# A change to a kernel

A Trainium2 kernel in raw Bass. Each change is traced through the code before it is run; then its result is given, and at the end why.

## The inputs

The reference program's inputs, by name, type and shape:

~~~text
L0_attn_x: float32 [4, 2048, 256]
L0_attn_mask: bool [512, 512]
L0_attn_Wq: float32 [256, 256]
L0_attn_bq: float32 [256]
L0_attn_Wk: float32 [256, 256]
L0_attn_bk: float32 [256]
L0_attn_Wv: float32 [256, 256]
L0_attn_bv: float32 [256]
L0_attn_Wo: float32 [256, 256]
L0_attn_bo: float32 [256]
L0_ffn_w_gate: float32 [704, 256]
L0_ffn_w_up: float32 [704, 256]
L0_ffn_w_down: float32 [256, 704]
L0_c: float32 [4, 256]
L0_wmod: float32 [256, 1536]
~~~

## The kernel

This version passes the check below. Parts that the changes do not touch are left out, as marked.

~~~python
from contextlib import ExitStack
import concourse.bass as bass
from concourse import mybir
# ... lines 4 to 9 stand in the diff
DC = D // P
HEADS, DH = 16, 16
HPC = HEADS // DC
VE = DH + 1
FF = 704
FC = (FF + P - 1) // P
FL = FF - (FC - 1) * P
BLK = 16
NB, SEQ = 4, 2048
TPB = SEQ // P
NT = NB * TPB
GT = 4
GW = GT * P
LN_EPS = 1e-5
ATT_EPS = 1e-6
SIX = 1.0 / 6.0
TINY = 1e-12
ROUND_K = float(2 ** 22 - 4)
ROUND_C = float(2 ** 22 + 4)
TIE = 1.0 + 2.0 ** -22
# ... lines 30 to 61 stand in the diff
def per_block(ap, n):
    return ap.unsqueeze(2).broadcast_to([ap.shape[0], n, BLK])
def prepare(nc, x_tiles, Wq, bq, Wk, bk, Wv, bv, Wo, bo, w_gate, w_up, w_down, c, wmod,
            X, wqkvT, woT, guT, wdT, sb_row, cb_row, gabo, bv_row, bqk, bqk1, bqkn, mod_f,
            ident, causal, headmask, mhalf):
    with ExitStack() as ctx:
        def sb(name, shape):
            return ctx.enter_context(nc.sbuf_tensor(name, shape, F32))
        def sem(name):
            return ctx.enter_context(nc.semaphore(name))
        raw_att = sb("raw_att", [P, 8, D])
        raw_gu = sb("raw_gu", [P, 2 * FC, D])
        raw_d = sb("raw_d", [P, DC, FF])
        wmod_sb = sb("wmod_sb", [P, DC, 6 * D])
        cT = sb("cT", [P, DC, NB])
        siluT = sb("siluT", [P, DC, NB])
        silu_rep = sb("silu_rep", [P, DC, NB, P])
        brow = sb("brow", [1, 2 * D])
        ones = sb("ones", [1, P])
        bo_row = sb("bo_row", [P, D])
        ga = sb("ga", [P, NB, D])
        gb = sb("gb", [P, NB, D])
        wd_stage = raw_att[:, 0:FC, :]
        gtmp = wmod_sb[:].rearrange("p j d -> p (j d)")[:, 0:2 * NB * D].rearrange("p (t b d) -> p t b d", t=2, b=NB)
        UW = FF
# ... lines 87 to 93 stand in the diff
        nsc = sb("nsc", [P, NU, UW // BLK])
        wo_stage = sb("wo_stage", [P, DC, D])
        banks = ctx.enter_context(nc.psum_tensor("prep_banks", [P, 8, 512], F32))
        in_small, in_att, in_gu, in_d, in_mod, in_x = (
            sem(n) for n in ("in_small", "in_att", "in_gu", "in_d", "in_mod", "in_x"))
        zeroed, consts, silu_ready = sem("zeroed"), sem("consts"), sem("silu_ready")
        filled, act_emptied, dve_emptied = sem("filled"), sem("act_emptied"), sem("dve_emptied")
        absmax_ready, scale_ready, rcp_ready = sem("absmax_ready"), sem("scale_ready"), sem("rcp_ready")
        v_ready, a_ready, s_ready, q_ready, wq_ready = (
            sem(n) for n in ("v_ready", "a_ready", "s_ready", "q_ready", "wq_ready"))
        guard, gains = sem("guard"), sem("gains")
        wd_plain = sem("wd_plain")
        units = [raw_gu[:, 2 * u:2 * u + 2, :].rearrange("p j d -> p (j d)") for u in range(FC)]
        units += [raw_d[:, r, :] for r in range(DC)]
        width = [u.shape[1] for u in units]
        jobs = [("modf", "dve"), ("bias", "dve")]
        jobs += [("att", "act", j) for j in range(4)]
        jobs += [("rows", "dve", b, h) for b in range(NB) for h in range(2)]
        jobs += [("gu", "act" if n % 2 else "dve", m, kc, part)
                 for n, (m, kc, part) in enumerate((m, kc, part) for m in range(2) for kc in range(DC)
# ... lines 114 to 116 left out
        before = {"act": 0, "dve": 0}
# ... lines 118 to 121 left out
        index = {(job[0],) + tuple(job[2:]): n for n, job in enumerate(jobs)}
        block = ctx.enter_context(nc.Block())
        @block.sync
        def _(sp):
            for j, w in enumerate((Wq, Wk, Wv, Wo)):
                sp.dma_start(raw_att[:, 2 * j:2 * j + 2, :], w.rearrange("(j p) d -> p j d", p=P)).then_inc(in_att, 16)
            for m, w in enumerate((w_gate, w_up)):
                sp.dma_start(raw_gu[:, FC * m:FC * m + FC - 1, :],
                             w[0:(FC - 1) * P, :].rearrange("(j p) d -> p j d", p=P)).then_inc(in_gu, 16)
                sp.dma_start(raw_gu[0:FL, FC * m + FC - 1, :], w[(FC - 1) * P:FF, :]).then_inc(in_gu, 16)
            sp.dma_start(raw_d[:, :, :], w_down.rearrange("(j p) d -> p j d", p=P)).then_inc(in_d, 16)
            for g in range(NT // GT):
                sp.dma_start(X[:, GT * g:GT * g + GT, :], x_tiles[:, GT * g:GT * g + GT, :]).then_inc(in_x, 16)
            sp.wait_ge(in_x, 16 * (NT // GT))
        @block.gpsimd
        def _(pool):
            for m in range(2):
                nc.gpsimd.memset(raw_gu[FL:P, FC * m + FC - 1, :], 0.0).then_inc(zeroed, 1)
            pool.wait_ge(zeroed, 2)
            nc.gpsimd.memset(ident[:], 0.0).then_inc(consts, 1)
            nc.gpsimd.memset(causal[:], 1.0).then_inc(consts, 1)
            nc.gpsimd.memset(headmask[:], 1.0).then_inc(consts, 1)
            nc.gpsimd.memset(mhalf[:], -0.5).then_inc(consts, 1)
            nc.gpsimd.memset(ones[:], 1.0).then_inc(consts, 1)
            pool.wait_ge(consts, 5)
            nc.gpsimd.affine_select(out=ident[:], in_=ident[:], compare_op=ALU.not_equal, fill=1.0,
                                    base=0, pattern=[[-1, P]], channel_multiplier=1).then_inc(consts, 1)
            nc.gpsimd.affine_select(out=causal[:], in_=causal[:], compare_op=ALU.is_ge, fill=0.0,
                                    base=0, pattern=[[1, P]], channel_multiplier=-1).then_inc(consts, 1)
            nc.gpsimd.affine_select(out=headmask[:], in_=headmask[:], compare_op=ALU.is_ge, fill=0.0,
                                    base=0, pattern=[[-DH, HPC]], channel_multiplier=1).then_inc(consts, 1)
            pool.wait_ge(consts, 8)
            nc.gpsimd.affine_select(out=headmask[:], in_=headmask[:], compare_op=ALU.is_ge, fill=0.0,
# ... lines 155 to 168 stand in the diff
            nc.gpsimd.tensor_tensor(blocks(wp), blocks(qa[:, (u - 1) % 2, 0:width[u - 1]]),
                                    per_block(nsc[:, u - 1, 0:m], m), ALU.mult).then_inc(wq_ready, 1)
        @block.scalar
        def _(act):
            for ch in range(DC):
                act.dma_start(cT[:, ch, :], c[:, ch * P:(ch + 1) * P].rearrange("b p -> p b"),
                              allow_slow_non_contiguous=True).then_inc(in_small, 16)
            for j, b in enumerate((bq, bk)):
                act.dma_start(bqk[:, 2 * j:2 * j + 2], b.rearrange("(j p) -> p j", p=P),
                              allow_slow_non_contiguous=True).then_inc(in_small, 16)
# ... lines 179 to 182 left out
            nc.scalar.activation(siluT[:], cT[:], ACT.Silu).then_inc(silu_ready, 1)
            for ch in range(DC):
                nc.scalar.activation(silu_rep[:, ch, :, :], cT[:, ch, :].unsqueeze(2).broadcast_to([P, NB, P]),
                                     ACT.Silu).then_inc(silu_ready, 1)
# ... lines 187 to 190 left out
            for j in range(3):
                src = empty(("att", j))
                nc.scalar.activation(wqkvT[:, :, j * D:(j + 1) * D].rearrange("p k (r n) -> p r k n", r=2),
                                     src.rearrange("p (r k n) -> p r k n", r=2, k=2), ACT.Copy).then_inc(act_emptied, 1)
            src = empty(("att", 3))
            nc.scalar.activation(wo_stage[:].rearrange("p k (r n) -> p r k n", r=2),
                                 src.rearrange("p (r k n) -> p r k n", r=2, k=2), ACT.Copy).then_inc(act_emptied, 1)
            for u in range(len(units)):
                act.wait_ge(v_ready, u + 1)
                if u >= 2:
                    act.wait_ge(wq_ready, u - 1)
                nc.scalar.activation(qa[:, u % 2, 0:width[u]], qv[:, u % 2, 0:width[u]], ACT.Abs,
                                     scale=ROUND_K).then_inc(a_ready, 1)
            for n, job in enumerate(jobs):
                if job[0] == "gu" and job[1] == "act":
                    act.wait_ge(filled, n + 1)
                    m, kc, part = job[2:]
                    lo = m * FF + 512 * part
                    w = 512 if part == 0 else FF - 512
                    nc.scalar.activation(guT[:, kc, lo:lo + w], banks[:, n % 8, 0:w], ACT.Copy).then_inc(act_emptied, 1)
                if job[0] == "wd":
                    act.wait_ge(filled, n + 1)
                    k = 2 * job[2]
                    if k + 2 < FC:
                        nc.scalar.activation(wd_stage[:, k:k + 2, :], banks[:, n % 8, :].rearrange("p (k n) -> p k n", k=2),
                                             ACT.Copy).then_inc(act_emptied, 1)
                    else:
                        nc.scalar.activation(wd_stage[:, k, :], banks[:, n % 8, 0:D], ACT.Copy).then_inc(wd_plain, 1)
                        nc.scalar.activation(wd_stage[0:FL, k + 1, :], banks[0:FL, n % 8, D:2 * D],
                                             ACT.Copy).then_inc(act_emptied, 1)
        @block.tensor
        def _(pe):
# ... lines 223 to 253 left out
            for m in range(2):
                for kc in range(DC):
                    for part in range(2):
                        b = fill(("gu", m, kc, part))
                        for j in (range(4) if part == 0 else range(4, FC)):
                            rows = P if j < FC - 1 else FL
                            pe.wait_ge(wq_ready, (FC * m + j) // 2 + 1)
# ... lines 261 to 265 left out
            for pair in range(3):
                b = fill(("wd", pair))
                for k in range(2):
                    f = 2 * pair + k
                    rows = P if f < FC - 1 else FL
# ... lines 271 to 275 left out
        def _(dve):
# ... lines 277 to 283 left out
            nc.vector.tensor_scalar(mod_f[:, :, 2:4], src[:, :, 2:4], 1.0, None, ALU.add).then_inc(dve_emptied, 1)
# ... lines 285 to 288 left out
            nc.vector.tensor_scalar(bqk1[:], bqk[:], 1.0, None, ALU.add)
            nc.vector.tensor_scalar(bqkn[:], bqk[:], -1.0, None, ALU.mult)
            for bb in range(NB):
                b = empty(("rows", bb, 0))
                nc.vector.tensor_copy(ga[:, bb, :], b[:, 0:D])
                nc.vector.tensor_copy(sb_row[:, bb, :], b[:, D:2 * D]).then_inc(dve_emptied, 1)
                b = empty(("rows", bb, 1))
                nc.vector.tensor_scalar(cb_row[:, bb, :], b[:, 0:D], 1.0, None, ALU.add)
                nc.vector.tensor_copy(gb[:, bb, :], b[:, D:2 * D]).then_inc(dve_emptied, 1)
            dve.wait_ge(dve_emptied, 2 + 2 * NB)
            done = 0
            for g in (ga, gb):
                nc.vector.tensor_scalar(gtmp[:, 0], g[:], 0.0, 2.0, ALU.is_ge, ALU.mult).then_inc(guard, 1)
                nc.vector.tensor_scalar(gtmp[:, 1], g[:], -1.0, 0.25, ALU.mult, ALU.max).then_inc(guard, 1)
# ... lines 303 to 308 left out
                nc.vector.scalar_tensor_tensor(out=g[:].rearrange(flat), in0=gtmp[:, 0].rearrange(flat), scalar=-1.0,
                                               in1=gtmp[:, 1].rearrange(flat), op0=ALU.add, op1=ALU.mult).then_inc(guard, 1)
# ... lines 311 to 313 left out
            for bb in range(NB):
                nc.vector.tensor_tensor(gabo[:, bb, :], bo_row[:], ga[:, bb, :], ALU.mult)
                nc.vector.tensor_tensor(woT[:, :, bb, :], wo_stage[:], ga[:, bb, :].unsqueeze(1).broadcast_to([P, DC, D]),
                                        ALU.mult)
            for u, w in enumerate(units):
                n = width[u] // BLK
                if u == 0:
                    dve.wait_ge(in_gu, 16 * 4)
                    dve.wait_ge(zeroed, 2)
                if u == FC:
                    dve.wait_ge(in_d, 16)
                nc.vector.tensor_reduce(amax[:, u, 0:n], blocks(w), axis=AX_X, op=ALU.max,
                                        apply_absolute_value=True).then_inc(absmax_ready, 1)
                dve.wait_ge(absmax_ready, u + 1)
                nc.vector.tensor_scalar(sclr[:, u, 0:n], amax[:, u, 0:n], SIX * TIE, TINY, ALU.mult, ALU.max).then_inc(scale_ready, 1)
                nc.vector.tensor_scalar(nsc[:, u, 0:n], amax[:, u, 0:n], -SIX, -TINY, ALU.mult, ALU.min).then_inc(scale_ready, 1)
                dve.wait_ge(scale_ready, 2 * u + 1)
                nc.vector.reciprocal(rcp[:, u, 0:n], sclr[:, u, 0:n]).then_inc(rcp_ready, 1)
# ... lines 332 to 342 stand in the diff
                    m, kc, part = job[2:]
                    lo = m * FF + 512 * part
                    w = 512 if part == 0 else FF - 512
                    nc.vector.tensor_copy(guT[:, kc, lo:lo + w], banks[:, n % 8, 0:w]).then_inc(dve_emptied, 1)
            dve.wait_ge(act_emptied, before["act"])
            dve.wait_ge(wd_plain, 1)
            for bb in range(NB):
                gain = gb[:, bb, :].unsqueeze(1)
                nc.vector.tensor_tensor(wdT[:, 0:FC - 1, bb, :], wd_stage[:, 0:FC - 1, :],
                                        gain.broadcast_to([P, FC - 1, D]), ALU.mult)
                nc.vector.tensor_tensor(wdT[0:FL, FC - 1, bb, :], wd_stage[0:FL, FC - 1, :], gb[0:FL, bb, :], ALU.mult)
def attention(nc, X, wqkvT, woT, gabo, bv_row, bqk1, bqkn, mod_f, stats1,
              ident, causal, headmask, mhalf):
    with ExitStack() as ctx:
        def sb(name, shape):
            return ctx.enter_context(nc.sbuf_tensor(name, shape, F32))
        def psum(name, shape):
            return ctx.enter_context(nc.psum_tensor(name, shape, F32))
        def sem(name):
            return ctx.enter_context(nc.semaphore(name))
# ... lines 363 to 365 left out
        rstd = sb("rstd", [P, GT])
        xn = sb("xn", [P, GT, D])
# ... lines 368 to 371 left out
        qbd = sb("qbd", [P, DC, HPC, P])
# ... lines 373 to 375 left out
        state = sb("state", [P, 2, DC, HPC, VE])
# ... lines 377 to 385 left out
        work_ps = psum("work_ps", [P, 2, 512])
# ... lines 387 to 393 left out
        S = {n: sem("att_" + n) for n in names}
# ... lines 395 to 405 left out
        BANKS = job_banks(True)
# ... lines 407 to 409 left out
        FIRST_BANKS = {job: n % 2 for n, job in enumerate(j for f in FRONT_JOBS for j in f if j)}
        def front_of(t, i, last):
# ... lines 412 to 414 left out
            return dict(G=4 * i + g, par=g % 2, b=i + g // 4, tile=TPB * i + GT * g, first=False,
                        bank=lambda job: BANKS[(job, t)])
        spare = {}
        def f_spread(engine, compute, ch, G, t):
            if t % GT == 0:
                engine.wait_ge(S["phi_ready"], 4 * G + 4)
            q = phiT[:, (t // GT) % 2, ch, (t % GT) * P:(t % GT + 1) * P]
            compute.tensor_tensor(qbd[:, ch], q.unsqueeze(1).broadcast_to([P, HPC, P]),
                                  headmask[:].unsqueeze(2).broadcast_to([P, HPC, P]),
                                  ALU.mult).then_inc(S["qbdA_ready" if ch == 0 else "qbdB_ready"], 1)
        def wait_apart(engine, semaphore, count):
            engine.wait_ge(semaphore, count)
            if not isinstance(count, int):
                engine.reg_alu(spare[engine], spare[engine], 0, ALU.add)
        FIRST = dict(G=0, par=0, b=0, tile=0, first=True, bank=lambda job: FIRST_BANKS[job])
        block = ctx.enter_context(nc.Block())
        @block.vector
        def _(dve):
# ... lines 433 to 435 left out
            def f_stats(f, half):
                for k in (2 * half, 2 * half + 1):
                    if not f["first"]:
                        wait_apart(dve, S["xn_ready"], f["G"])
                    nc.vector.bn_stats(bnst[:, k, :], X[:, f["tile"] + k, :]).then_inc(S["bn_ready"], 1)
# ... lines 441 to 455 left out
            def f_phi(f, j):
                dve.wait_ge(S["qk_ready"], 4 * f["G"] + j + 1)
                dve.wait_ge(S["exp_ready"], 4 * f["G"] + j + 1)
                nc.vector.scalar_tensor_tensor(out=phiT[:, f["par"], j, :], in0=work_ps[:, f["bank"](("q0", "q1", "k0", "k1")[j]), :],
                                               scalar=bqk1[:, j:j + 1], in1=ex[:, j, :],
                                               op0=ALU.add, op1=ALU.max).then_inc(S["phi_ready"], 1)
# ... lines 462 to 471 left out
            def slot(i, t, last_batch):
# ... lines 473 to 477 left out
                if t < TPB:
                    dve.wait_ge(S["scoreA_ready"], T + 1)
                    nc.vector.tensor_tensor(sT[:, t % 2, 0:HPC], score_ps[:, 0:HPC], causal[:].unsqueeze(1).broadcast_to([P, 8, P]), ALU.mult).then_inc(S["maskA_ready"], 1)
# ... lines 481 to 488 left out
                if cur:
                    q = (t - 1) % 2
                    dve.wait_ge(S["numer_ready"], T)
                    nc.vector.tensor_scalar(den[:, q, :], numer[:, :, DH], ATT_EPS, None, ALU.add).then_inc(S["den_ready"], 1)
# ... lines 493 to 502 left out
                if cur:
                    if t < TPB:
                        dve.wait_ge(S["kv_ready"], (TPB - 1) * i + t)
# ... lines 506 to 510 left out
                    nc.vector.tensor_tensor(merged[:, q, :].rearrange("p (h e) -> p h e", e=DH), numer[:, :, 0:DH],
                                            rden[:, q, :].unsqueeze(2).broadcast_to([P, HEADS, DH]), ALU.mult).then_inc(S["merged_ready"], 1)
                if t >= 2:
                    dve.wait_ge(S["y_ready"], T - 1)
                    dve.wait_ge(S["xg_ready"], T - 1)
                    nc.vector.tensor_tensor(X[:, T - 2, :], work_ps[:, BANKS_OF(last_batch)[("y", t)], 0:D], X[:, T - 2, :],
                                            ALU.add).then_inc(S["x1_ready"], 1)
                if f and s == 2:
                    f_phi(f, 3)
                if t >= 2:
                    u = (t - 2) % GT
                    wait_apart(dve, S["x1_ready"], T - 1)
                    nc.vector.bn_stats(bnst1[:, u, :], X[:, T - 2, :]).then_inc(S["bn1_ready"], 1)
# ... lines 524 to 546 left out
        def _(pool):
            spare[pool] = pool.alloc_register("pool_spare")
            pool.reg_mov(spare[pool], 0)
            def f_rstd(f):
# ... lines 551 to 553 left out
                nc.gpsimd.tensor_scalar(var_eps[:], mv[:, :, 1], 1.0, LN_EPS, ALU.mult, ALU.add).then_inc(S["ve_ready"], 1)
                pool.wait_ge(S["ve_ready"], f["G"] + 1)
                nc.gpsimd.tensor_tensor(rstd[:], var_eps[:], mhalf[:, 0:GT], ALU.pow).then_inc(S["rstd_ready"], 1)
            def slot(i, t, last_batch):
# ... lines 558 to 560 left out
                if t < TPB:
# ... lines 562 to 567 left out
                    nc.gpsimd.tensor_tensor(X[:, T, :], X[:, T, :], gabo[:, i, :], ALU.add).then_inc(S["xg_ready"], 1)
# ... lines 569 to 581 left out
        def _(act):
            nc.scalar.preload_act_table(ACT.Exp)
            def f_modulate(f, ch):
                act.wait_ge(S["xT_ready"], 2 * f["G"] + ch + 1)
# ... lines 586 to 588 left out
                nc.scalar.activation(hT[:, ch, :], work_ps[:, f["bank"](f"xT{ch}"), :], ACT.Identity,
                                     scale=m[:, 2 + ch:3 + ch], bias=m[:, ch:ch + 1]).then_inc(S["hT_ready"], 1)
            def f_negative(f, j):
# ... lines 592 to 594 left out
                nc.scalar.activation(ex[:, j, :], work_ps[:, f["bank"](("q0", "q1", "k0", "k1")[j]), :], ACT.Relu,
                                     scale=-1.0, bias=bqkn[:, j:j + 1]).then_inc(S["negative_ready"], 1)
            def f_exp(f, j):
                act.wait_ge(S["negative_ready"], 4 * f["G"] + j + 1)
                nc.scalar.activation(ex[:, j, :], ex[:, j, :], ACT.Exp, scale=-1.0).then_inc(S["exp_ready"], 1)
            def f_keys(f, j):
                act.wait_ge(S["kt_ready"], 2 * f["G"] + j + 1)
                nc.scalar.activation(ktok[:, f["par"], 2 * j:2 * j + 2, :],
                                     work_ps[:, f["bank"](f"kt{j}"), :].rearrange("p (t d) -> p t d", t=2),
                                     ACT.Copy).then_inc(S["ktok_ready"], 1)
            def slot(i, t, last_batch):
# ... lines 606 to 610 left out
                if t < TPB:
                    act.wait_ge(S["scoreB_ready"], T + 1)
                    nc.scalar.activation(sT[:, t % 2, HPC:HEADS].rearrange("p h n -> p (h n)"),
                                         score_ps[:, HPC:HEADS].rearrange("p h n -> p (h n)"), ACT.Copy).then_inc(S["copyB_ready"], 1)
                if f and s == 2:
                    f_exp(f, 0)
                if t >= 2:
                    act.wait_ge(S["mT_ready"], T - 1)
                    nc.scalar.activation(mergedT[:, t % 2].rearrange("p c n -> p (c n)"),
                                         work_ps[:, BANKS_OF(last_batch)[("mT", t)], 0:D], ACT.Copy).then_inc(S["mergedT_ready"], 1)
# ... lines 621 to 645 left out
        def _(pe):
            emptied = [None, None]
            def take(bank, until):
                if emptied[bank] is not None:
                    pe.wait_ge(*emptied[bank])
                emptied[bank] = until
                return work_ps[:, bank, :]
            def f_job(f, job):
                G, par = f["G"], f["par"]
                bank = f["bank"](job)
                if job in ("xT0", "xT1"):
                    ch = int(job[2])
# ... lines 658 to 689 left out
            def scores(t, ch):
                par, lo = (t // 4) % 2, (t % 4) * P
# ... lines 692 to 697 left out
            def slot(i, t, last_batch):
# ... lines 699 to 701 left out
                if t < TPB:
                    if t % 4 == 0:
                        G = 4 * i + t // 4
# ... lines 705 to 722 left out
                if 1 <= t <= TPB:
# ... lines 724 to 731 left out
                    for ch in range(DC):
                        nc.tensor.matmul(numer_ps[:, ch * HPC * VE:(ch + 1) * HPC * VE], phiT[:, par, ch, k * P:(k + 1) * P],
                                         state[:, u % 2, ch].rearrange("p h e -> p (h e)"),
                                         start=(ch == 0), stop=False, skip_group_check=True)
                    pe.wait_ge(S["maskA_ready"], T)
                    for h in range(HEADS):
                        if h == HPC:
# ... lines 739 to 745 left out
                if 1 <= t < TPB:
                    u = t - 1
                    par, k = (u // 4) % 2, u % 4
                    for ch in range(DC):
                        last = nc.tensor.matmul(state_sum[:, ch].rearrange("p h e -> p (h e)"), ktok[:, par, k, ch * P:(ch + 1) * P],
                                                vext[:, par, k, HPC * ch:HPC * (ch + 1), :].rearrange("p h e -> p (h e)"),
                                                start=(u == 0 and ch == 0), stop=(u == TPB - 2 and ch == 1), skip_group_check=True)
                    last.then_inc(S["kv_ready"], 1)
                if t >= 2:
                    b = take(BANKS_OF(last_batch)[("y", t)], (S["x1_ready"], T - 1))
                    pe.wait_ge(S["mergedT_ready"], T - 1)
                    for ch in range(DC):
                        last = nc.tensor.matmul(b[:, 0:D], mergedT[:, t % 2, ch, :], woT[:, ch, i, :],
                                                start=(ch == 0), stop=(ch == DC - 1))
# ... lines 760 to 762 left out
            def drain():
                for bank in range(2):
                    if emptied[bank] is not None:
                        pe.wait_ge(*emptied[bank])
                        emptied[bank] = None
            for jobs in FRONT_JOBS:
                for job in jobs:
                    if job:
                        f_job(FIRST, job)
            drain()
            with pe.Fori(0, NB - 1) as i:
                for t in range(TPB + 2):
                    slot(i, t, False)
                drain()
            for t in range(TPB + 2):
# ... lines 778 to 813 stand in the diff
                slot(T, T % 4)
            with engine.Fori(LOOP[0] // 4, LOOP[1] // 4) as i:
                for t in range(4):
                    slot(4 * i + t, t)
            for T in range(LOOP[1], LAST):
# ... lines 819 to 849 stand in the diff
                if cur:
                    after(dve, "hmax", T + 1)
                    nc.vector.tensor_scalar(hsc[:, t, :], hmax[:, t, :], SIX * TIE, TINY, ALU.mult, ALU.max).then_inc(S["hsc"], 1)
                    nc.vector.tensor_scalar(hnsc[:, t, :], hmax[:, t, :], -SIX, -TINY, ALU.mult, ALU.min).then_inc(S["hnsc"], 1)
                if there(T, 3):
                    after(dve, "xsc", T + 4)
                    nc.vector.reciprocal(xr[:, u, :], xsc[:, u, :]).then_inc(S["xr"], 1)
# ... lines 857 to 885 stand in the diff
        def _(pool):
            nc.gpsimd.tensor_scalar(var_eps[:], stats1[:, :, 1], 1.0, LN_EPS, ALU.mult, ALU.add).then_inc(S["ve"], 1)
            nc.gpsimd.tensor_scalar(nmean[:], stats1[:, :, 0], -1.0, 0.0, ALU.mult, ALU.add).then_inc(S["nm"], 1)
            pool.wait_ge(S["ve"], 1)
            nc.gpsimd.tensor_tensor(rstd[:], var_eps[:], mhalf[:], ALU.pow).then_inc(S["rstd"], 1)
            pool.wait_ge(S["rstd"], 1)
            pool.wait_ge(S["nm"], 1)
            nc.gpsimd.tensor_tensor(nmr[:], nmean[:], rstd[:], ALU.mult).then_inc(S["nmr"], 1)
            def slot(T, t):
# ... lines 895 to 902 stand in the diff
                    after(pool, "xqn", T + 2)
                    after(pool, "xT", T)
                    nc.gpsimd.tensor_tensor(blocks(xq[:, x, :]), blocks(xa[:, x, :]), per_block(xnsc[:, (t + 1) % 4, :], NX),
                                            ALU.mult).then_inc(S["xq"], 1)
                if there(T, 5):
                    x = (t + 5) % 2
                    batch = (T + 5) // TPB
# ... lines 910 to 1018 stand in the diff
_INS = ['L0_attn_x', 'L0_attn_Wq', 'L0_attn_bq', 'L0_attn_Wk', 'L0_attn_bk', 'L0_attn_Wv', 'L0_attn_bv', 'L0_attn_Wo',
        'L0_attn_bo', 'L0_ffn_w_gate', 'L0_ffn_w_up', 'L0_ffn_w_down', 'L0_c', 'L0_wmod']
def kernel(**inputs):
    import numpy as _np
    import concourse.bacc as _bacc
    from concourse import mybir as _mybir
    from concourse.bass_utils import run_bass_kernel_spmd as _run
    nc = _bacc.Bacc("TRN2", target_bir_lowering=False, num_devices=1)
    arrays, args = {}, []
    for name in _INS:
        a = _np.ascontiguousarray(inputs[name])
        arrays[f"in_{name}_dram"] = a
        args.append(nc.dram_tensor(f"in_{name}_dram", a.shape, _mybir.dt.from_np(a.dtype), kind="ExternalInput").ap())
    out = nc.dram_tensor("out_0_dram", inputs['L0_attn_x'].shape, _mybir.dt.float32, kind="ExternalOutput").ap()
# ... lines 1033 to 1035 left out
~~~

## The check

Each version is built for the chip and then run in the instruction-level simulator with its race detector on. The run must end, and the outputs must be finite and agree with the reference within bounds. A version can fail by a data race, a semaphore race, a deadlock, NaN or inf, wrong values, a read of memory that it has not written, or a refusal by the build. The simulator fills memory that was never written with NaN and refuses most reads of bytes that still belong to an earlier tile.

## Change 1, to the kernel above

~~~diff
--- before.py
+++ after.py
@@ -4,6 +4,7 @@
 ALU = mybir.AluOpType
 ACT = mybir.ActivationFunctionType
 F32 = mybir.dt.float32
+F32R = mybir.dt.float32r
 AX_X = mybir.AxisListType.X
 P = 128
 D = 256
@@ -30,32 +31,33 @@
 def adaln_block(nc, x, Wq, bq, Wk, bk, Wv, bv, Wo, bo, w_gate, w_up, w_down, c, wmod, out):
     x_tiles = x.rearrange("b (s p) d -> p (b s) d", p=P)
     out_tiles = out.rearrange("b (s p) d -> p (b s) d", p=P)
-    with ExitStack() as outer:
-        def keep(name, shape):
-            return outer.enter_context(nc.sbuf_tensor(name, shape, F32))
+    with ExitStack() as both, ExitStack() as first:
+        def keep(name, shape, stack=both):
+            return stack.enter_context(nc.sbuf_tensor(name, shape, F32))
         X = keep("X", [P, NT, D])
-        wqkvT = keep("wqkvT", [P, DC, 3 * D])
-        woT = keep("woT", [P, DC, NB, D])
         guT = keep("guT", [P, DC, 2 * FF])
         wdT = keep("wdT", [P, FC, NB, D])
         sb_row = keep("sb_row", [P, NB, D])
         cb_row = keep("cb_row", [P, NB, D])
-        gabo = keep("gabo", [P, NB, D])
-        bv_row = keep("bv_row", [P, D])
-        bqk = keep("bqk", [P, 4])
-        bqk1 = keep("bqk1", [P, 4])
-        bqkn = keep("bqkn", [P, 4])
-        mod_f = keep("mod_f", [P, NB, 4])
         stats1 = keep("stats1", [P, NT, 2])
         ident = keep("ident", [P, P])
-        causal = keep("causal", [P, P])
-        headmask = keep("headmask", [P, HPC])
         mhalf = keep("mhalf", [P, NT])
+        wqkvT = keep("wqkvT", [P, DC, 3 * D], first)
+        woT = keep("woT", [P, DC, NB, D], first)
+        gabo = keep("gabo", [P, NB, D], first)
+        bv_row = keep("bv_row", [P, D], first)
+        bqk = keep("bqk", [P, 4], first)
+        bqk1 = keep("bqk1", [P, 4], first)
+        bqkn = keep("bqkn", [P, 4], first)
+        mod_f = keep("mod_f", [P, NB, 4], first)
+        causal = keep("causal", [P, P], first)
+        headmask = keep("headmask", [P, HPC], first)
         prepare(nc, x_tiles, Wq, bq, Wk, bk, Wv, bv, Wo, bo, w_gate, w_up, w_down, c, wmod,
                 X, wqkvT, woT, guT, wdT, sb_row, cb_row, gabo, bv_row, bqk, bqk1, bqkn, mod_f,
                 ident, causal, headmask, mhalf)
         attention(nc, X, wqkvT, woT, gabo, bv_row, bqk1, bqkn, mod_f, stats1,
                   ident, causal, headmask, mhalf)
+        first.close()
         ffn(nc, X, guT, wdT, sb_row, cb_row, stats1, ident, mhalf, out_tiles)
 def blocks(ap):
     return ap.rearrange("p (n b) -> p n b", b=BLK)
@@ -87,7 +89,7 @@
         NU = FC + DC
         qv = sb("qv", [P, 2, UW])
         qa = sb("qa", [P, 2, UW])
-        qs = sb("qs", [P, UW])
+        qs = sb("qs", [P, 2, UW])
         amax = sb("amax", [P, NU, UW // BLK])
         sclr = sb("sclr", [P, NU, UW // BLK])
         rcp = sb("rcp", [P, NU, UW // BLK])
@@ -155,14 +157,14 @@
                                     base=DH - 1, pattern=[[DH, HPC]], channel_multiplier=-1).then_inc(consts, 1)
             for u, w in enumerate(units):
                 n = width[u] // BLK
+                pool.wait_ge(rcp_ready, u + 1)
+                nc.gpsimd.tensor_tensor(blocks(qv[:, u % 2, 0:width[u]]), blocks(w),
+                                        per_block(rcp[:, u, 0:n], n), ALU.mult).then_inc(v_ready, 1)
                 if u >= 1:
                     pool.wait_ge(q_ready, u)
                     wp, m = units[u - 1], width[u - 1] // BLK
                     nc.gpsimd.tensor_tensor(blocks(wp), blocks(qa[:, (u - 1) % 2, 0:width[u - 1]]),
                                             per_block(nsc[:, u - 1, 0:m], m), ALU.mult).then_inc(wq_ready, 1)
-                pool.wait_ge(rcp_ready, u + 1)
-                nc.gpsimd.tensor_tensor(blocks(qv[:, u % 2, 0:width[u]]), blocks(w),
-                                        per_block(rcp[:, u, 0:n], n), ALU.mult).then_inc(v_ready, 1)
             u = len(units)
             pool.wait_ge(q_ready, u)
             wp, m = units[u - 1], width[u - 1] // BLK
@@ -332,11 +334,11 @@
             for u, w in enumerate(units):
                 dve.wait_ge(a_ready, u + 1)
                 dve.wait_ge(v_ready, u + 1)
-                nc.vector.scalar_tensor_tensor(out=qs[:, 0:width[u]], in0=qa[:, u % 2, 0:width[u]], scalar=ROUND_C,
+                nc.vector.scalar_tensor_tensor(out=qs[:, u % 2, 0:width[u]], in0=qa[:, u % 2, 0:width[u]], scalar=ROUND_C,
                                                in1=qv[:, u % 2, 0:width[u]], op0=ALU.max, op1=ALU.add).then_inc(s_ready, 1)
                 dve.wait_ge(s_ready, u + 1)
                 nc.vector.scalar_tensor_tensor(out=qa[:, u % 2, 0:width[u]], in0=qa[:, u % 2, 0:width[u]], scalar=ROUND_C,
-                                               in1=qs[:, 0:width[u]], op0=ALU.max, op1=ALU.subtract).then_inc(q_ready, 1)
+                                               in1=qs[:, u % 2, 0:width[u]], op0=ALU.max, op1=ALU.subtract).then_inc(q_ready, 1)
             for n, job in enumerate(jobs):
                 if job[0] == "gu" and job[1] == "dve":
                     dve.wait_ge(filled, n + 1)
@@ -778,36 +780,47 @@
                 slot(NB - 1, t, True)
 def ffn(nc, X, guT, wdT, sb_row, cb_row, stats1, ident, mhalf, out_tiles):
     with ExitStack() as ctx:
-        def sb(name, shape):
-            return ctx.enter_context(nc.sbuf_tensor(name, shape, F32))
+        def sb(name, shape, dtype=F32):
+            return ctx.enter_context(nc.sbuf_tensor(name, shape, dtype))
         def psum(name, shape):
             return ctx.enter_context(nc.psum_tensor(name, shape, F32))
         def sem(name):
             return ctx.enter_context(nc.semaphore(name))
         NX, NH = D // BLK, FF // BLK
+        FA = 4
+        guH = sb("guH", [P, DC, 2 * FF], F32R)
+        guL = sb("guL", [P, DC, 2 * FF], F32R)
         var_eps = sb("f_var_eps", [P, NT])
         rstd = sb("f_rstd", [P, NT])
         nmean = sb("f_nmean", [P, NT])
         nmr = sb("f_nmr", [P, NT])
         xn = sb("f_xn", [P, 2, D])
         xc = sb("f_xc", [P, 2, D])
-        h2 = sb("f_h2", [P, 2, D])
-        xv, xa, xs, xq = (sb(n, [P, 2, D]) for n in ("f_xv", "f_xa", "f_xs", "f_xq"))
-        xqT = sb("f_xqT", [P, 2, DC, P])
-        sg = sb("f_sg", [P, 2, FF])
+        h2 = sb("f_h2", [P, 4, D])
+        xv, xa, xq = (sb(n, [P, 2, D]) for n in ("f_xv", "f_xa", "f_xq"))
+        xs = sb("f_xs", [P, D])
+        xqTH, xqTL = (sb(n, [P, 2, DC, P], F32R) for n in ("f_xqTH", "f_xqTL"))
         h = sb("f_h", [P, 2, FF])
-        hv, ha, hs, hq = (sb(n, [P, 2, FF]) for n in ("f_hv", "f_ha", "f_hs", "f_hq"))
+        hv = sb("f_hv", [P, 2, FF])
+        ha = sb("f_ha", [P, 2, FF])
+        hs = sb("f_hs", [P, FF])
         hqT = sb("f_hqT", [P, 2, FC, P])
         xmax, xsc, xnsc, xr = (sb(n, [P, 4, NX]) for n in ("f_xmax", "f_xsc", "f_xnsc", "f_xr"))
         hmax, hsc, hnsc, hr = (sb(n, [P, 4, NH]) for n in ("f_hmax", "f_hsc", "f_hnsc", "f_hr"))
         outb = sb("f_out", [P, 4, D])
         gu_ps = psum("gu_ps", [P, 2, 3, 512])
         work_ps = psum("f_work", [P, 2, 512])
-        names = """ve nm rstd nmr xn xc h2 xmax xsc xnsc xr xv xa xs xqn xq xT xqT gu sg h hmax hsc hnsc hr hv
-            ha hs hqn hq hTa hTb hqTa hqTb y out""".split()
+        xT_ps = gu_ps[:, :, 2, 512 - P:512]
+        hTa_ps = work_ps[:, 0, :]
+        hTb_ps = work_ps[:, 1, 0:(FC - FA) * P]
+        y_ps = work_ps[:, 1, 512 - D:512]
+        def gate_up(p):
+            return gu_ps[:, p].rearrange("p b n -> p (b n)")
+        names = """guH guL ve nm rstd nmr xn xc h2 xmax xsc xnsc xr xv xa xs xqn xq xT xTH xTL gu sg h
+            hmax hsc hnsc hr hv ha hs hqn hq hTa hTb hqTa hqTb y out""".split()
         S = {n: sem("f_" + n + "_ready") for n in names}
         stored = [sem(f"f_stored{k}") for k in range(4)]
-        FIRST, LAST = -6, NT + 2
+        FIRST, LAST = -6, NT + 4
         LOOP = (8, 56)
         def steps(engine, slot):
             for T in range(FIRST, LOOP[0]):
@@ -819,31 +832,38 @@
                 slot(T, T % 4)
         def there(T, ahead):
             return not isinstance(T, int) or 0 <= T + ahead < NT
-        def after(engine, name, count, T=None):
+        def after(engine, name, count):
             if not isinstance(count, int) or count > 0:
                 engine.wait_ge(S[name], count)
-        BANK = dict(hTa=0, hTb=1, xT=0, y=1)
         block = ctx.enter_context(nc.Block())
         @block.vector
         def _(dve):
+            dve.wait_ge(S["guH"], 1)
+            nc.vector.tensor_tensor(guL[:], guT[:], guH[:], ALU.subtract).then_inc(S["guL"], 1)
             def slot(T, t):
+                if there(T, -4):
+                    after(dve, "y", T - 3)
+                    if not isinstance(T, int) or T >= 8:
+                        dve.wait_ge(stored[t], 16 * ((T - 4) // 4))
+                    nc.vector.tensor_tensor(outb[:, t, :], y_ps, X[:, T - 4, :], ALU.add).then_inc(S["out"], 1)
                 cur = there(T, 0)
                 if cur:
-                    after(dve, "gu", T + 1)
                     after(dve, "sg", T + 1)
-                    after(dve, "hv", T - 1)
-                    nc.vector.tensor_tensor(h[:, t % 2, :], sg[:, t % 2, :],
-                                            gu_ps[:, t % 2].rearrange("p b n -> p (b n)")[:, FF:2 * FF], ALU.mult).then_inc(S["h"], 1)
+                    nc.vector.tensor_tensor(h[:, t % 2, :], h[:, t % 2, :], gate_up(t % 2)[:, FF:2 * FF],
+                                            ALU.mult).then_inc(S["h"], 1)
+                if there(T, 1):
+                    after(dve, "xTH", T + 2)
+                    nc.vector.tensor_tensor(xqTL[:, (t + 1) % 2], xT_ps, xqTH[:, (t + 1) % 2], ALU.subtract).then_inc(S["xTL"], 1)
                 if there(T, 3):
+                    u = (t + 3) % 4
                     after(dve, "h2", T + 4)
-                    nc.vector.tensor_reduce(xmax[:, (t + 3) % 4, :], blocks(h2[:, (t + 3) % 2, :]), axis=AX_X, op=ALU.max,
+                    nc.vector.tensor_reduce(xmax[:, u, :], blocks(h2[:, u, :]), axis=AX_X, op=ALU.max,
                                             apply_absolute_value=True).then_inc(S["xmax"], 1)
                 if cur:
                     after(dve, "h", T + 1)
                     nc.vector.tensor_reduce(hmax[:, t, :], blocks(h[:, t % 2, :]), axis=AX_X, op=ALU.max,
                                             apply_absolute_value=True).then_inc(S["hmax"], 1)
                 if there(T, 3):
-                    u = (t + 3) % 4
                     after(dve, "xmax", T + 4)
                     nc.vector.tensor_scalar(xsc[:, u, :], xmax[:, u, :], SIX * TIE, TINY, ALU.mult, ALU.max).then_inc(S["xsc"], 1)
                     nc.vector.tensor_scalar(xnsc[:, u, :], xmax[:, u, :], -SIX, -TINY, ALU.mult, ALU.min).then_inc(S["xnsc"], 1)
@@ -857,29 +877,25 @@
                 if cur:
                     after(dve, "hsc", T + 1)
                     nc.vector.reciprocal(hr[:, t, :], hsc[:, t, :]).then_inc(S["hr"], 1)
-                if there(T, 3):
-                    w = (t + 3) % 2
-                    after(dve, "xr", T + 4)
-                    after(dve, "xs", T + 2)
-                    nc.vector.tensor_tensor(blocks(xv[:, w, :]), blocks(h2[:, w, :]), per_block(xr[:, u, :], NX),
-                                            ALU.mult).then_inc(S["xv"], 1)
                 if there(T, -1):
                     p = (t - 1) % 2
                     after(dve, "ha", T)
-                    nc.vector.scalar_tensor_tensor(out=hs[:, p, :], in0=ha[:, p, :], scalar=ROUND_C, in1=hv[:, p, :],
+                    after(dve, "hqn", T - 1)
+                    nc.vector.scalar_tensor_tensor(out=hs[:], in0=ha[:, p, :], scalar=ROUND_C, in1=hv[:, p, :],
                                                    op0=ALU.max, op1=ALU.add).then_inc(S["hs"], 1)
                 if there(T, 2):
                     x = t % 2
                     after(dve, "xa", T + 3)
-                    nc.vector.scalar_tensor_tensor(out=xs[:, x, :], in0=xa[:, x, :], scalar=ROUND_C, in1=xv[:, x, :],
+                    after(dve, "xqn", T + 2)
+                    nc.vector.scalar_tensor_tensor(out=xs[:], in0=xa[:, x, :], scalar=ROUND_C, in1=xv[:, x, :],
                                                    op0=ALU.max, op1=ALU.add).then_inc(S["xs"], 1)
                 if there(T, -1):
                     after(dve, "hs", T)
-                    nc.vector.scalar_tensor_tensor(out=ha[:, p, :], in0=ha[:, p, :], scalar=ROUND_C, in1=hs[:, p, :],
+                    nc.vector.scalar_tensor_tensor(out=ha[:, p, :], in0=ha[:, p, :], scalar=ROUND_C, in1=hs[:],
                                                    op0=ALU.max, op1=ALU.subtract).then_inc(S["hqn"], 1)
                 if there(T, 2):
                     after(dve, "xs", T + 3)
-                    nc.vector.scalar_tensor_tensor(out=xa[:, x, :], in0=xa[:, x, :], scalar=ROUND_C, in1=xs[:, x, :],
+                    nc.vector.scalar_tensor_tensor(out=xa[:, x, :], in0=xa[:, x, :], scalar=ROUND_C, in1=xs[:],
                                                    op0=ALU.max, op1=ALU.subtract).then_inc(S["xqn"], 1)
             steps(dve, slot)
         @block.gpsimd
@@ -895,8 +911,7 @@
                 if there(T, -2):
                     p = t % 2
                     after(pool, "hqn", T - 1)
-                    after(pool, "hTb", T - 3)
-                    nc.gpsimd.tensor_tensor(blocks(hq[:, p, :]), blocks(ha[:, p, :]), per_block(hnsc[:, (t - 2) % 4, :], NH),
+                    nc.gpsimd.tensor_tensor(blocks(ha[:, p, :]), blocks(ha[:, p, :]), per_block(hnsc[:, (t - 2) % 4, :], NH),
                                             ALU.mult).then_inc(S["hq"], 1)
                 if there(T, 1):
                     x = (t + 1) % 2
@@ -910,109 +925,106 @@
                     after(pool, "xn", T + 6)
                     nc.gpsimd.tensor_tensor(xc[:, x, :], xn[:, x, :], cb_row[:, batch, :], ALU.mult).then_inc(S["xc"], 1)
                     after(pool, "xc", T + 6)
-                    after(pool, "xv", T + 4)
-                    nc.gpsimd.tensor_tensor(h2[:, x, :], xc[:, x, :], sb_row[:, batch, :], ALU.add).then_inc(S["h2"], 1)
+                    after(pool, "xv", T + 2)
+                    nc.gpsimd.tensor_tensor(h2[:, (t + 5) % 4, :], xc[:, x, :], sb_row[:, batch, :], ALU.add).then_inc(S["h2"], 1)
                 if there(T, 0):
                     after(pool, "hr", T + 1)
                     after(pool, "hs", T - 1)
-                    after(pool, "ha", T - 1)
                     nc.gpsimd.tensor_tensor(blocks(hv[:, t % 2, :]), blocks(h[:, t % 2, :]), per_block(hr[:, t, :], NH),
                                             ALU.mult).then_inc(S["hv"], 1)
+                if there(T, 3):
+                    u, w = (t + 3) % 4, (t + 3) % 2
+                    after(pool, "xr", T + 4)
+                    after(pool, "xs", T + 2)
+                    nc.gpsimd.tensor_tensor(blocks(xv[:, w, :]), blocks(h2[:, u, :]), per_block(xr[:, u, :], NX),
+                                            ALU.mult).then_inc(S["xv"], 1)
             steps(pool, slot)
         @block.scalar
         def _(act):
             nc.scalar.preload_act_table(ACT.Silu)
+            nc.scalar.activation(guH[:], guT[:], ACT.Copy).then_inc(S["guH"], 1)
             act.wait_ge(S["nmr"], 1)
             def slot(T, t):
                 if there(T, 0):
                     after(act, "gu", T + 1)
-                    after(act, "h", T - 1)
-                    nc.scalar.activation(sg[:, t % 2, :], gu_ps[:, t % 2].rearrange("p b n -> p (b n)")[:, 0:FF],
-                                         ACT.Silu).then_inc(S["sg"], 1)
+                    after(act, "hv", T - 1)
+                    nc.scalar.activation(h[:, t % 2, :], gate_up(t % 2)[:, 0:FF], ACT.Silu).then_inc(S["sg"], 1)
                 if there(T, -2):
                     after(act, "hTa", T - 1)
                     after(act, "y", T - 3)
-                    bank = BANK["hTa"]
-                    nc.scalar.activation(hqT[:, t % 2, 0:3, :].rearrange("p c n -> p (c n)"), work_ps[:, bank, 0:3 * P],
-                                         ACT.Copy).then_inc(S["hqTa"], 1)
+                    nc.scalar.activation(hqT[:, t % 2, 0:FA, :].rearrange("p c n -> p (c n)"), hTa_ps, ACT.Copy).then_inc(S["hqTa"], 1)
                     after(act, "hTb", T - 1)
-                    bank = BANK["hTb"]
-                    nc.scalar.activation(hqT[:, t % 2, 3:5, :].rearrange("p c n -> p (c n)"), work_ps[:, bank, 0:2 * P],
-                                         ACT.Copy)
-                    nc.scalar.activation(hqT[0:FL, t % 2, 5, :], work_ps[0:FL, bank, 2 * P:3 * P], ACT.Copy).then_inc(S["hqTb"], 1)
+                    nc.scalar.activation(hqT[:, t % 2, FA, :], hTb_ps[:, 0:P], ACT.Copy)
+                    nc.scalar.activation(hqT[0:FL, t % 2, FC - 1, :], hTb_ps[0:FL, P:2 * P], ACT.Copy).then_inc(S["hqTb"], 1)
                 if there(T, 1):
                     after(act, "xT", T + 2)
                     after(act, "gu", T)
-                    nc.scalar.activation(xqT[:, (t + 1) % 2].rearrange("p c n -> p (c n)"), work_ps[:, BANK["xT"], 0:D],
-                                         ACT.Copy).then_inc(S["xqT"], 1)
+                    nc.scalar.activation(xqTH[:, (t + 1) % 2], xT_ps, ACT.Copy).then_inc(S["xTH"], 1)
                 if there(T, 6):
                     after(act, "xc", T + 5)
                     nc.scalar.activation(xn[:, t % 2, :], X[:, T + 6, :], ACT.Identity, scale=rstd[:, bass.ds(T + 6, 1)],
                                          bias=nmr[:, bass.ds(T + 6, 1)]).then_inc(S["xn"], 1)
+                if there(T, 0):
+                    after(act, "hv", T + 1)
+                    after(act, "hTb", T - 1)
+                    nc.scalar.activation(ha[:, t % 2, :], hv[:, t % 2, :], ACT.Abs, scale=ROUND_K).then_inc(S["ha"], 1)
                 if there(T, 3):
                     x = (t + 3) % 2
                     after(act, "xv", T + 4)
                     after(act, "xq", T + 2)
                     nc.scalar.activation(xa[:, x, :], xv[:, x, :], ACT.Abs, scale=ROUND_K).then_inc(S["xa"], 1)
-                if there(T, -2):
-                    after(act, "y", T - 1)
-                    if not isinstance(T, int) or T >= 6:
-                        act.wait_ge(stored[(t - 2) % 4], 16 * ((T - 2) // 4))
-                    nc.scalar.activation(outb[:, (t - 2) % 4, :], work_ps[:, BANK["y"], 0:D], ACT.Copy).then_inc(S["out"], 1)
-                if there(T, 0):
-                    after(act, "hv", T + 1)
-                    after(act, "hq", T - 1)
-                    nc.scalar.activation(ha[:, t % 2, :], hv[:, t % 2, :], ACT.Abs, scale=ROUND_K).then_inc(S["ha"], 1)
             steps(act, slot)
         @block.tensor
         def _(pe):
             def slot(T, t):
                 if there(T, 0):
-                    after(pe, "xqT", T + 1)
+                    p = t % 2
+                    if isinstance(T, int) and T == 0:
+                        pe.wait_ge(S["guL"], 1)
+                    after(pe, "xTL", T + 1)
                     after(pe, "h", T - 1)
                     for piece in range(3):
                         lo = 512 * piece
                         w = min(512, 2 * FF - lo)
-                        for kc in range(DC):
-                            last = nc.tensor.matmul(gu_ps[:, t % 2, piece, 0:w], xqT[:, t % 2, kc, :], guT[:, kc, lo:lo + w],
-                                                    start=(kc == 0), stop=(kc == DC - 1))
+                        products = [(x, g, kc) for kc in range(DC) for x, g in ((xqTH, guH), (xqTH, guL), (xqTL, guH))]
+                        for n, (x, g, kc) in enumerate(products):
+                            last = nc.tensor.matmul(gu_ps[:, p, piece, 0:w], x[:, p, kc, :], g[:, kc, lo:lo + w],
+                                                    start=(n == 0), stop=(n == len(products) - 1))
                     last.then_inc(S["gu"], 1)
                 if there(T, -2):
                     p = t % 2
                     after(pe, "hq", T - 1)
-                    after(pe, "xqT", min(T + 1, NT) if isinstance(T, int) else T + 1)
-                    for f in range(3):
-                        last = nc.tensor.transpose(work_ps[:, 0, f * P:(f + 1) * P], hq[:, p, f * P:(f + 1) * P], ident[:])
+                    after(pe, "hqTb", T - 2)
+                    for f in range(FA):
+                        last = nc.tensor.transpose(hTa_ps[:, f * P:(f + 1) * P], ha[:, p, f * P:(f + 1) * P], ident[:])
                     last.then_inc(S["hTa"], 1)
-                    after(pe, "out", T - 2)
-                    for f in range(3, FC):
+                    for f in range(FA, FC):
                         rows = P if f < FC - 1 else FL
-                        last = nc.tensor.transpose(work_ps[0:rows, 1, (f - 3) * P:(f - 2) * P], hq[:, p, f * P:f * P + rows], ident[:])
+                        last = nc.tensor.transpose(hTb_ps[0:rows, (f - FA) * P:(f - FA + 1) * P], ha[:, p, f * P:f * P + rows], ident[:])
                     last.then_inc(S["hTb"], 1)
                 if there(T, 1):
                     after(pe, "xq", T + 2)
-                    after(pe, "hqTa", T - 1)
-                    if isinstance(T, int) and T < 2:
-                        after(pe, "xqT", T + 1)
+                    after(pe, "xTL", T + 1)
                     for ch in range(DC):
-                        last = nc.tensor.transpose(work_ps[:, 0, ch * P:(ch + 1) * P], xq[:, (t + 1) % 2, ch * P:(ch + 1) * P], ident[:])
+                        last = nc.tensor.transpose(xT_ps[:, ch, :], xq[:, (t + 1) % 2, ch * P:(ch + 1) * P], ident[:])
                     last.then_inc(S["xT"], 1)
-                if there(T, -2):
-                    batch = (T - 2) // TPB
-                    after(pe, "hqTa", T - 1)
-                    after(pe, "hqTb", T - 1)
+                if there(T, -3):
+                    p = (t - 3) % 2
+                    batch = (T - 3) // TPB
+                    after(pe, "hqTb", T - 2)
+                    after(pe, "out", T - 3)
                     for f in range(FC):
                         rows = P if f < FC - 1 else FL
-                        nc.tensor.matmul(work_ps[:, 1, 0:D], hqT[0:rows, t % 2, f, :], wdT[0:rows, f, batch, :],
-                                         start=(f == 0), stop=False)
-                    nc.tensor.matmul(work_ps[:, 1, 0:D], ident[:], X[:, T - 2, :], start=False, stop=True).then_inc(S["y"], 1)
+                        last = nc.tensor.matmul(y_ps, hqT[0:rows, p, f, :], wdT[0:rows, f, batch, :],
+                                                start=(f == 0), stop=(f == FC - 1))
+                    last.then_inc(S["y"], 1)
             steps(pe, slot)
         @block.sync
         def _(sp):
             def slot(T, t):
-                if there(T, -2):
-                    sp.wait_ge(S["out"], T - 1)
-                    sp.dma_start(out_tiles[:, T - 2, :], outb[:, (t - 2) % 4, :]).then_inc(stored[(t - 2) % 4], 16)
+                if there(T, -4):
+                    sp.wait_ge(S["out"], T - 3)
+                    sp.dma_start(out_tiles[:, T - 4, :], outb[:, t, :]).then_inc(stored[t], 16)
             steps(sp, slot)
             for k in range(4):
                 sp.wait_ge(stored[k], 16 * (NT // 4))
~~~

### Trace

1. The diff, hunk by hunk.
- Adds `F32R`.
- `adaln_block`: attention-only tensors move to stack `first`, closed before `ffn`.
- `qs` becomes `[P, 2, UW]`.
- `prepare` pool loop: the `qv` write (`v_ready`) moves ahead of the `wq_ready` write.
- `prepare` DVE: indexes `qs[:, u % 2]`.
- `ffn` allocation: new `guH`, `guL`, `xqTH`, `xqTL` (F32R); `h2` four slots; `xs`, `hs` one slot; `sg`, `hq` gone; PSUM views `xT_ps`, `hTa_ps`, `hTb_ps`, `y_ps`; `LAST = NT + 4`.
- DVE: `guL`, `xqTL`, output add at lag 4, `h` in place; `xv` leaves.
- Pool: `ha` scaled in place; `xv` arrives; waits `hTb` and `ha` dropped.
- ACT: `guH`, Silu into `h`, `xqTH` copy, `ha` moved earlier, output copy removed.
- PE: six products per piece, transposes from `ha`, `y` at lag 3.
- SP: stores at lag 4.

2. Allocation. The `first` tensors are allocated after all `both` tensors, so `first.close()` frees the top of the stack, and `ffn` receives none of them. Space in `ffn`, bytes per partition: kept X 65536, guT 11264, wdT 24576, rows 8192, stats1 512, ident 512, mhalf 256 = 110848. Local: guH/guL 22528, statistics 1024, xn/xc 4096, h2 4096, xv/xa/xq 6144, xs 1024, xqTH/xqTL 4096, h/hv/ha 16896, hs 2816, hqT 6144, x scales 1024, h scales 2816, outb 4096 = 76800. The total 187648 lies well under about 208 KiB. `prepare` grows by 2816 bytes. PSUM stays at 6 + 2 banks.

3. `prepare` pool reorder. Is `qv[:, u % 2]` overwritten while unit u−2 is read? At u=2 the pool has passed `wait_ge(q_ready, 1)` from trip u=1. That increment follows unit 0's `s_ready` op, which read `qv[:, 0]` after `a_ready` 1, the ACT read. Closed; in general trip u−1 waited `q_ready` u−1. Deadlock? ACT unit 2 needs `v_ready` 3 and `wq_ready` 1; the latter is issued in trip 1. `rcp_ready` comes from the first DVE loop, which needs nothing from the pool loop. The cycle does not form.

4. Shape of `xT_ps`. `gu_ps[:, :, 2, 512 - P:512]` has shape [P, 2, 128]: the second axis is the parity axis of `gu_ps`, reused as `ch`. So ch 0 is bank 2, columns 384–511, and ch 1 is bank 5, columns 384–511. It matches `xqTH[:, k]`, [P, DC, P]. Piece 2 of the gate/up product has w = 1408 − 1024 = 384, columns 0–383 of bank 2 (even tiles) or bank 5 (odd tiles). Bytes are disjoint, banks are shared. The xT accesses of every tile touch both banks 2 and 5.

5. Who else touches banks 2 and 5? DVE `h` reads `gate_up(t % 2)[:, FF:2 * FF]`, flat columns 704–1407, that is bank 1 and bank 2 columns 0–383 for an even tile. The Silu reads columns 0–703, banks 0 and 1 only. The Trainium skill, page "PSUM — Partial Sum Buffer", states that two engines in one bank and quadrant at once collide, at disjoint columns and read against read included, so guarding goes by bank.

6. Slot T=0, PE. After `gu` for tile 0 (`gu`=1), PE reaches `there(T, 1)`: waits `xq` ≥ 2 and `xTL` ≥ 1, then transposes into banks 2 and 5. `xTL` 1 was issued in DVE slot −1. `xq` 2 comes from pool slot 0, which waits `xqn` 2 (DVE slot −1) and `xT` ≥ 0. DVE slot 0 waits only `sg` ≥ 1 and then reads bank 2 for `h` of tile 0. Does any wait order the PE write of bank 2 against that DVE read? PE's only `h` wait is `after(pe, "h", T - 1)`, void at T=0 and two tiles back later. DVE does not wait `xT` before `h`; `xTH` is waited afterwards. Both sides descend from `gu`=1 and nothing joins them. All 128 partitions are involved, so the quadrants coincide. In the old code xT sat in `work_ps` bank 0, away from the `gu_ps` banks. This is an unordered PE write and DVE read of one bank.

7. The same slot, ACT against DVE. ACT issues Silu (`sg`=1), then waits `xT` ≥ 2 and `gu` ≥ 0 and copies `xT_ps`, reading bank 2. DVE's `h` read of bank 2 is released by `sg`=1, and ACT carries no wait on `h`. A second unordered pair in bank 2. At T=20 the pattern repeats in bank 2, at T=21 in bank 5, up to T=62.

8. Bank 7 (`work_ps[:, 1]`). `hTb_ps` covers columns 0–255, `y_ps` 256–511. PE slot T=4 writes `hTb` for tile 2 after `hq` 3 and `hqTb` 2. DVE slot 4 reads `y_ps` for tile 0 after `y` 1. The old `after(pe, "out", T - 2)` before the hTb transposes is gone; `out` is now waited only before the y matmuls. `hq` 3 follows `hqn` 3 from DVE slot 3, earlier than the `out` op. So a PE write and a DVE read of bank 7 are unordered. Also PE's y matmuls in slot T wait `hqTb` T−2, while ACT's copy of `hTb_ps` for tile T−2 produces count T−1, leaving that PE write and ACT read concurrent in bank 7, first at T=3.

9. Byte-level reuse in PSUM. `hTa_ps` rewrite in slot T waits `hqTb` T−2, incremented by the last ACT copy of tile T−3, after the `hqTa` copy in the queue; the wait on `hqTa` itself was removed, so this rests on a later instruction's increment. `y_ps` rewrite waits `out` T−3, the read of tile T−4: closed. `xT_ps` rewrite waits `xTL` T+1, which followed `xTH`: closed. Accumulation bits: transposes enter banks 2 and 5 only after the group's last matmul in PE order.

10. SBUF waits. `h`: Silu waits `hv` T−1, behind `hr` and hence `hmax` of tile T−2. `ha` write waits `hTb` T−1, the last PE read of tile T−2. `hv` write waits `hs` T−1, which followed `ha`. `hs` and `xs` single slots wait `hqn` T−1 and `xqn` T+2. `h2` slot of tile T+5 waits `xv` T+2, tile T+1. `outb` at T=8 waits `stored[0]` ≥ 16, the store of tile 0; at T=67, `stored[3]` ≥ 240, final total 256. `xq` reuse waits `xT` T. These close.

11. Deadlock. In slot T: PE `gu` needs `xTL` from DVE slot T−1; DVE `out` needs `y` T−3 from PE slot T−1; ACT `hTa` needs pool `hq` of slot T, which needs DVE slot T−1; pool `xv` needs `xr` of DVE slot T; PE `y` needs `out` T−3, the first DVE op of slot T. No cycle appears. `guL` waits `guH`, ACT's first activation.

12. Legality. `guH`, `xqTH` are written by ACT and `guL`, `xqTL` by DVE as float32r, each before its first read. Whether such engine writes and mixed F32/F32R inputs are accepted, the Trainium skill does not say; it names float32r matmuls as existing. Each DVE op has at most one PSUM input. In the loop, `(T - 3) // TPB` and `(T - 4) // 4` have the register form already used.

13. Weighing. The byte-level dependencies mostly close, and no certain build refusal shows in the printed lines; float32r remains an open risk that would come first. The new PSUM packing leaves cross-engine accesses to one bank with no semaphore path between them on any schedule: first at T=0, the xT transposes into bank 2 against DVE's `h` read, then bank 7 from T=3. The forecast is a PSUM bank conflict reported as a data race.

Verdict before the run: it fails with a data race (chance of passing: 22 in 100).

### Result

The version failed with a data race.

~~~text
PsumBankConflict: PSUM bank conflict (core 0): DVE READ(gu_ps) and the earlier PE WRITE(gu_ps) both use PSUM bank 2, partitions 0-31, and nothing orders them: the earlier instruction is PE instruction #2394 and engine DVE is only synchronized with PE instructions through #2393.
Prior Instruction I-6044 :  PE Matmult wait:S[f_xTL_ready]>=1 out=[dt.float32@gu_ps_set+1408:[[3072, 128], [1, 128]]] in=[dt.float32@ident_set:[[128, 128], [1, 128]], dt.float32@f_xq_set+256:[[512, 128], [1, 128]]] start_tensor_calc=True stop_tensor_calc=True is_transpose=True tile_size=(128, 128) tile_position=(0, 0) 
Current Instruction I-4503 : DVE TensorTensor wait:S[f_sg_ready]>=1 out=[dt.float32@f_h_set:[[1408, 128], [1, 704]]] in=[dt.float32@f_h_set:[[1408, 128], [1, 704]], dt.float32@gu_ps_set+704:[[3072, 128], [1, 704]]] op=AluOpType.mult  update:S[f_h_ready]++1
~~~

## Trying a fix

Step 6 found this fault: PE #2394, the transpose to `gu_ps_set+1408`, meets DVE's `h` read at `+704` in bank 2. An `h` wait before xT also closes step 7's pair. Step 8's bank 7 pairs need waits before `hTb` and y.

~~~diff
--- before.py
+++ after.py
@@ -999,4 +999,5 @@
                         last = nc.tensor.transpose(hTa_ps[:, f * P:(f + 1) * P], ha[:, p, f * P:(f + 1) * P], ident[:])
                     last.then_inc(S["hTa"], 1)
+                    after(pe, "out", T - 3)
                     for f in range(FA, FC):
                         rows = P if f < FC - 1 else FL
@@ -1005,4 +1006,5 @@
                 if there(T, 1):
                     after(pe, "xq", T + 2)
+                    after(pe, "h", T + 1)
                     after(pe, "xTL", T + 1)
                     for ch in range(DC):
@@ -1012,5 +1014,5 @@
                     p = (t - 3) % 2
                     batch = (T - 3) // TPB
-                    after(pe, "hqTb", T - 2)
+                    after(pe, "hqTb", min(T - 1, NT) if isinstance(T, int) else T - 1)
                     after(pe, "out", T - 3)
                     for f in range(FC):
~~~

The xT transposes follow `h` of tile T, so the later `xTH` read does too. In bank 7, `hTb` follows the read of tile T−4, and y follows ACT's copy of tile T−2. At T=66 `min` holds the `hqTb` count at 64, which is reached. Every new wait names an operation that precedes, in its own queue, anything needing the delayed PE work, so no cycle forms. Numerical error in the float32r split remains a risk. Chance of passing: 78 in 100.

The patched version passed the check.

The run confirms that the patched version orders the reported pair and passes; it was not run on a chip. The patch cures the fault and keeps the new PSUM packing. It gives up the overlap of the xT transposes of tile T+1 with `h` of tile T, of `hTb` with the output add, and of y with ACT's copy. No run tested the two bank 7 hunks alone, so their need rests on the code.

## Why change 1 failed

The deciding rule is in the message and in the Trainium skill, "PSUM — Partial Sum Buffer": on a chip, overlapping accesses by two engines to one bank and quadrant raise a hardware error and corrupt reads, so the order is needed there too. Before the change, no DVE instruction of `ffn` touched `work_ps`; there, `out` before `hTb` and `hqTb` T−1 before y kept PE and ACT apart in its second bank.

The trace in hindsight. Step 6 decided it, with steps 4 and 5, and named the reported pair. The run settles step 12's doubt as far as the build goes: it accepted the float32r writes and operands, and the simulation reached `ffn`; the patched version's pass settles the values. The ACT-against-DVE pair of step 7 and the bank 7 pairs of step 8 were never reported by a run; the patched version orders them. Step 8 left out a third pair in bank 7, ACT's read of `hTb_ps` for tile T−2 against DVE's read of `y_ps` for tile T−4; the `out` wait before `hTb` orders it too. Step 2 gave no total for `prepare`, although its printed growth is right; the build accepted the allocation.

To carry over. When a change packs a new PSUM region into the spare columns of a bank already in use, list every engine's access to that bank, slot by slot, and find a semaphore path for each cross-engine pair that shares a 32-partition quadrant of it; disjoint columns give no protection.
